# Attention phase, GpSimd queue: a one-element add issued ahead of the copies in the three-way bf16 split and in the value spread

A Trainium2 kernel in raw Bass, reviewed for correctness before it was run.

## The reference

~~~python
import numpy as np
import jax
import jax.numpy as jnp
def _softmax(x, axis=-1):
    return jax.nn.softmax(x, axis=axis)
def _gelu(x):
    return jax.nn.gelu(x, approximate=True)
def _silu(x):
    return jax.nn.silu(x)
def _sigmoid(x):
    return jax.nn.sigmoid(x)
def _layernorm(x, axis=-1, eps=1e-05):
    m = jnp.mean(x, axis=axis, keepdims=True)
    v = jnp.var(x, axis=axis, keepdims=True)
    return (x - m) / jnp.sqrt(v + eps)
def _scatter_add(tgt, idx, src, axis=0):
    return tgt.at[idx].add(src)
def _segment_sum(src, seg, n):
    return jax.ops.segment_sum(src, seg, n)
kernel_name = 'mk_macaron_d2_jaxref_r8_441be5'
def setup_inputs(seed: int=0):
    np.random.seed(seed)
    _w = jnp.asarray
    def _L0_attn_setup():
        import jax, jax.numpy as jnp
        import numpy as np
        DIM = 128
        HEADS = 16
        THS = 0.5
        C = float(np.e) * float(np.sqrt(1.0 / DIM))
        def _pm_c(key, shape):
            return jnp.where(jax.random.bernoulli(key, 0.5, shape), C, -C).astype(jnp.float32)
        key = jax.random.key(seed)
        ks = jax.random.split(key, 7)
        b, n = (2, 256)
        return {'x': jax.random.normal(ks[0], (b, n, DIM), jnp.float32), 'qkv_weight': _pm_c(ks[1], (3 * DIM, DIM)), 'qkv_weight_mask': jax.random.normal(ks[2], (3 * DIM, DIM), jnp.float32), 'out_weight': _pm_c(ks[3], (DIM, DIM)), 'out_weight_mask': jax.random.normal(ks[4], (DIM, DIM), jnp.float32), 'out_bias': _pm_c(ks[5], (DIM,)), 'out_bias_mask': jax.random.normal(ks[6], (DIM,), jnp.float32)}
    _L0_attn_in = _L0_attn_setup()
    def _L0_ffn_setup():
        import jax, jax.numpy as jnp
        import numpy as np
        E = 8
        D = 128
        DO = 128
        R = 64
        H = 32
        B, T = (8, 256)
        key = jax.random.key(seed)
        ks = jax.random.split(key, 12)
        s = lambda k, shape, fan: jax.random.normal(k, shape, jnp.float32) / np.sqrt(fan)
        return {'x': jax.random.normal(ks[0], (B, T, D), jnp.float32), 'W_base': s(ks[1], (D, DO), D), 'b_base': jnp.zeros((DO,), jnp.float32), 'Wd1': s(ks[2], (E, D, H), D), 'bd1': jnp.zeros((E, H), jnp.float32), 'Wd2': s(ks[3], (E, H, D), H), 'bd2': jnp.zeros((E, D), jnp.float32), 'Wa_down': s(ks[4], (E, D, R), D), 'ba_down': jnp.zeros((E, R), jnp.float32), 'Wa_up': s(ks[5], (E, R, DO), R), 'ba_up': jnp.zeros((E, DO), jnp.float32)}
    _L0_ffn_in = _L0_ffn_setup()
    def _L1_attn_setup():
        import jax, jax.numpy as jnp
        import numpy as np
        from jax import lax
        B, L, D, N, DT_RANK = (2, 256, 128, 16, 64)
        def _scan_op(l, r):
            g_l, h_l = l
            g_r, h_r = r
            return (g_l * g_r, g_r * h_l + h_r)
        key = jax.random.key(seed)
        ks = jax.random.split(key, 8)
        x = jax.random.normal(ks[0], (B, L, D), dtype=jnp.float32)
        conv_kernel = jax.random.normal(ks[1], (3, 1, D), dtype=jnp.float32) * (1.0 / np.sqrt(3.0))
        A_log = jnp.log(jnp.repeat(jnp.arange(1, N + 1, dtype=jnp.float32)[None, :], D, axis=0))
        W_bc = jax.random.normal(ks[2], (D, 2 * N), dtype=jnp.float32) * (1.0 / np.sqrt(D))
        b_bc = jnp.zeros((2 * N,), dtype=jnp.float32)
        Dcoeff = jnp.ones((D,), dtype=jnp.float32)
        W_dt = jax.random.normal(ks[3], (D, DT_RANK), dtype=jnp.float32) * (1.0 / np.sqrt(D))
        b_dt = jnp.zeros((DT_RANK,), dtype=jnp.float32)
        W_dtp = jax.random.normal(ks[4], (DT_RANK, D), dtype=jnp.float32) * (1.0 / np.sqrt(DT_RANK))
        u01 = jax.random.uniform(ks[5], (D,), dtype=jnp.float32, minval=0.001, maxval=0.1)
        b_dtp = u01 + jnp.log(1.0 - jnp.exp(-u01))
        return {'x': x, 'conv_kernel': conv_kernel, 'A_log': A_log, 'W_bc': W_bc, 'b_bc': b_bc, 'Dcoeff': Dcoeff, 'W_dt': W_dt, 'b_dt': b_dt, 'W_dtp': W_dtp, 'b_dtp': b_dtp}
    _L1_attn_in = _L1_attn_setup()
    def _L1_ffn_setup():
        import jax, jax.numpy as jnp
        import numpy as np
        H = 128
        I = 4 * H
        E = 8
        K = 2
        B, S = (2, 128)
        STD = 0.02 / np.sqrt(H)
        key = jax.random.key(seed)
        ks = jax.random.split(key, 8)
        x = jax.random.normal(ks[0], (B, S, H), dtype=jnp.float32)
        gate_w = jax.random.normal(ks[1], (H, E), dtype=jnp.float32) * STD
        bias = jnp.zeros((E,), dtype=jnp.float32)
        up_w = jax.random.normal(ks[2], (E, H, I), dtype=jnp.float32) * STD
        up_b = jnp.zeros((E, I), dtype=jnp.float32)
        down_w = jax.random.normal(ks[3], (E, I, H), dtype=jnp.float32) * STD
        down_b = jnp.zeros((E, H), dtype=jnp.float32)
        sw_up = jax.random.normal(ks[4], (H, I), dtype=jnp.float32) * STD
        sb_up = jnp.zeros((I,), dtype=jnp.float32)
        sw_down = jax.random.normal(ks[5], (I, H), dtype=jnp.float32) * STD
        sb_down = jnp.zeros((H,), dtype=jnp.float32)
        return {'x': x, 'gate_w': gate_w, 'bias': bias, 'up_w': up_w, 'up_b': up_b, 'down_w': down_w, 'down_b': down_b, 'sw_up': sw_up, 'sb_up': sb_up, 'sw_down': sw_down, 'sb_down': sb_down}
    _L1_ffn_in = _L1_ffn_setup()
    _d = {'L0_attn_x': _L0_attn_in['x'], 'L0_attn_qkv_weight': _L0_attn_in['qkv_weight'], 'L0_attn_qkv_weight_mask': _L0_attn_in['qkv_weight_mask'], 'L0_attn_out_weight': _L0_attn_in['out_weight'], 'L0_attn_out_weight_mask': _L0_attn_in['out_weight_mask'], 'L0_attn_out_bias': _L0_attn_in['out_bias'], 'L0_attn_out_bias_mask': _L0_attn_in['out_bias_mask'], 'L0_ffn_W_base': _L0_ffn_in['W_base'], 'L0_ffn_b_base': _L0_ffn_in['b_base'], 'L0_ffn_Wd1': _L0_ffn_in['Wd1'], 'L0_ffn_bd1': _L0_ffn_in['bd1'], 'L0_ffn_Wd2': _L0_ffn_in['Wd2'], 'L0_ffn_bd2': _L0_ffn_in['bd2'], 'L0_ffn_Wa_down': _L0_ffn_in['Wa_down'], 'L0_ffn_ba_down': _L0_ffn_in['ba_down'], 'L0_ffn_Wa_up': _L0_ffn_in['Wa_up'], 'L0_ffn_ba_up': _L0_ffn_in['ba_up'], 'L1_attn_conv_kernel': _L1_attn_in['conv_kernel'], 'L1_attn_A_log': _L1_attn_in['A_log'], 'L1_attn_W_bc': _L1_attn_in['W_bc'], 'L1_attn_b_bc': _L1_attn_in['b_bc'], 'L1_attn_Dcoeff': _L1_attn_in['Dcoeff'], 'L1_attn_W_dt': _L1_attn_in['W_dt'], 'L1_attn_b_dt': _L1_attn_in['b_dt'], 'L1_attn_W_dtp': _L1_attn_in['W_dtp'], 'L1_attn_b_dtp': _L1_attn_in['b_dtp'], 'L1_ffn_gate_w': _L1_ffn_in['gate_w'], 'L1_ffn_bias': _L1_ffn_in['bias'], 'L1_ffn_up_w': _L1_ffn_in['up_w'], 'L1_ffn_up_b': _L1_ffn_in['up_b'], 'L1_ffn_down_w': _L1_ffn_in['down_w'], 'L1_ffn_down_b': _L1_ffn_in['down_b'], 'L1_ffn_sw_up': _L1_ffn_in['sw_up'], 'L1_ffn_sb_up': _L1_ffn_in['sb_up'], 'L1_ffn_sw_down': _L1_ffn_in['sw_down'], 'L1_ffn_sb_down': _L1_ffn_in['sb_down']}
    _x0 = _d['L0_attn_x']
    _d['L0_attn_x'] = jax.random.normal(jax.random.fold_in(jax.random.key(seed), 1), (8, 512, 128), dtype=_x0.dtype)
    del _x0
    return _d
def reference(L0_attn_x, L0_attn_qkv_weight, L0_attn_qkv_weight_mask, L0_attn_out_weight, L0_attn_out_weight_mask, L0_attn_out_bias, L0_attn_out_bias_mask, L0_ffn_W_base, L0_ffn_b_base, L0_ffn_Wd1, L0_ffn_bd1, L0_ffn_Wd2, L0_ffn_bd2, L0_ffn_Wa_down, L0_ffn_ba_down, L0_ffn_Wa_up, L0_ffn_ba_up, L1_attn_conv_kernel, L1_attn_A_log, L1_attn_W_bc, L1_attn_b_bc, L1_attn_Dcoeff, L1_attn_W_dt, L1_attn_b_dt, L1_attn_W_dtp, L1_attn_b_dtp, L1_ffn_gate_w, L1_ffn_bias, L1_ffn_up_w, L1_ffn_up_b, L1_ffn_down_w, L1_ffn_down_b, L1_ffn_sw_up, L1_ffn_sb_up, L1_ffn_sw_down, L1_ffn_sb_down):
    def _L0_attn_ref(x, qkv_weight, qkv_weight_mask, out_weight, out_weight_mask, out_bias, out_bias_mask):
        import jax, jax.numpy as jnp
        import numpy as np
        DIM = 128
        HEADS = 16
        THS = 0.5
        C = float(np.e) * float(np.sqrt(1.0 / DIM))
        def _pm_c(key, shape):
            return jnp.where(jax.random.bernoulli(key, 0.5, shape), C, -C).astype(jnp.float32)
        b, n, _ = x.shape
        h, d = (HEADS, DIM // HEADS)
        dt = x.dtype
        g_qkv = (jax.nn.sigmoid(qkv_weight_mask) > THS).astype(dt)
        qkv = jnp.einsum('bnk,ok->bno', x, g_qkv * qkv_weight)
        qkv = qkv.reshape(b, n, 3, h, d)
        q, k, v = (jnp.transpose(qkv[:, :, i], (0, 2, 1, 3)) for i in range(3))
        scale = DIM ** (-0.5)
        dots = jnp.einsum('bhid,bhjd->bhij', q, k) * scale
        attn = jax.nn.softmax(dots, axis=-1)
        out = jnp.einsum('bhij,bhjd->bhid', attn, v)
        out = jnp.transpose(out, (0, 2, 1, 3)).reshape(b, n, h * d)
        g_w = (jax.nn.sigmoid(out_weight_mask) > THS).astype(dt)
        g_b = (jax.nn.sigmoid(out_bias_mask) > THS).astype(dt)
        out = jnp.einsum('bnk,ok->bno', out, g_w * out_weight) + g_b * out_bias
        return out
    def _L0_ffn_ref(x, W_base, b_base, Wd1, bd1, Wd2, bd2, Wa_down, ba_down, Wa_up, ba_up):
        import jax, jax.numpy as jnp
        import numpy as np
        E = 8
        D = 128
        DO = 128
        R = 64
        H = 32
        B, T = (8, 256)
        base = jnp.einsum('btd,do->bto', x, W_base) + b_base
        h = jax.nn.relu(jnp.einsum('btd,edh->ebth', x, Wd1) + bd1[:, None, None, :])
        recon = jnp.einsum('ebth,ehd->ebtd', h, Wd2) + bd2[:, None, None, :]
        losses = jnp.mean((recon - x[None]) ** 2, axis=(2, 3))
        idx = jnp.argmin(losses, axis=0)
        a = jax.nn.relu(jnp.einsum('btd,bdr->btr', x, Wa_down[idx]) + ba_down[idx][:, None, :])
        adapter_out = jnp.einsum('btr,bro->bto', a, Wa_up[idx]) + ba_up[idx][:, None, :]
        return base + adapter_out
    def _L1_attn_ref(x, conv_kernel, A_log, W_bc, b_bc, Dcoeff, W_dt, b_dt, W_dtp, b_dtp):
        import jax, jax.numpy as jnp
        import numpy as np
        from jax import lax
        B, L, D, N, DT_RANK = (2, 256, 128, 16, 64)
        def _scan_op(l, r):
            g_l, h_l = l
            g_r, h_r = r
            return (g_l * g_r, g_r * h_l + h_r)
        u = lax.conv_general_dilated(x, conv_kernel, window_strides=(1,), padding='SAME', dimension_numbers=('NWC', 'WIO', 'NWC'), feature_group_count=D)
        u = jax.nn.silu(u)
        Acoeff = -jnp.exp(A_log)
        BC = u @ W_bc + b_bc
        Bcoeff, Ccoeff = jnp.split(BC, 2, axis=-1)
        dt = (u @ W_dt + b_dt) @ W_dtp + b_dtp
        dt = jnp.log1p(jnp.exp(dt))
        alpha = jnp.exp(jnp.einsum('dn,bld->bldn', Acoeff, dt))
        beta = jnp.einsum('bln,bld,bld->bldn', Bcoeff, x, dt)
        _, hs = lax.associative_scan(_scan_op, (alpha, beta), axis=1)
        y = jnp.einsum('bln,bldn->bld', Ccoeff, hs)
        y = y + x * Dcoeff[None, None, :]
        return y
    def _L1_ffn_ref(x, gate_w, bias, up_w, up_b, down_w, down_b, sw_up, sb_up, sw_down, sb_down):
        import jax, jax.numpy as jnp
        import numpy as np
        H = 128
        I = 4 * H
        E = 8
        K = 2
        B, S = (2, 128)
        STD = 0.02 / np.sqrt(H)
        b, s, h = x.shape
        xf = x.reshape(-1, h)
        T = xf.shape[0]
        scores = jax.nn.sigmoid(xf @ gate_w + bias)
        top_scores, top_idx = jax.lax.top_k(scores, K)
        top_scores = top_scores / (jnp.sum(top_scores, axis=-1, keepdims=True) + 1e-06)
        w = jnp.zeros((T, E), dtype=xf.dtype).at[jnp.arange(T)[:, None], top_idx].add(top_scores)
        up = jnp.einsum('th,ehi->tei', xf, up_w) + up_b
        hact = jax.nn.gelu(up, approximate=False)
        eo = jnp.einsum('tei,eih->teh', hact, down_w) + down_b
        combined = jnp.einsum('teh,te->th', eo * 0.1, w)
        shared = (jax.nn.gelu(xf @ sw_up + sb_up, approximate=False) @ sw_down + sb_down) * 0.1
        out = (shared + combined).reshape(b, s, h)
        out = out / (jnp.max(jnp.abs(out), axis=-1, keepdims=True) + 1e-06)
        return out
    x = L0_attn_x
    x = x + 0.5 * _L0_ffn_ref(_layernorm(x, axis=-1), L0_ffn_W_base, L0_ffn_b_base, L0_ffn_Wd1, L0_ffn_bd1, L0_ffn_Wd2, L0_ffn_bd2, L0_ffn_Wa_down, L0_ffn_ba_down, L0_ffn_Wa_up, L0_ffn_ba_up)
    x = x + _L0_attn_ref(_layernorm(x, axis=-1), L0_attn_qkv_weight, L0_attn_qkv_weight_mask, L0_attn_out_weight, L0_attn_out_weight_mask, L0_attn_out_bias, L0_attn_out_bias_mask)
    x = x + 0.5 * _L0_ffn_ref(_layernorm(x, axis=-1), L0_ffn_W_base, L0_ffn_b_base, L0_ffn_Wd1, L0_ffn_bd1, L0_ffn_Wd2, L0_ffn_bd2, L0_ffn_Wa_down, L0_ffn_ba_down, L0_ffn_Wa_up, L0_ffn_ba_up)
    x = x + 0.5 * _L1_ffn_ref(_layernorm(x, axis=-1), L1_ffn_gate_w, L1_ffn_bias, L1_ffn_up_w, L1_ffn_up_b, L1_ffn_down_w, L1_ffn_down_b, L1_ffn_sw_up, L1_ffn_sb_up, L1_ffn_sw_down, L1_ffn_sb_down)
    x = x + _L1_attn_ref(_layernorm(x, axis=-1), L1_attn_conv_kernel, L1_attn_A_log, L1_attn_W_bc, L1_attn_b_bc, L1_attn_Dcoeff, L1_attn_W_dt, L1_attn_b_dt, L1_attn_W_dtp, L1_attn_b_dtp)
    x = x + 0.5 * _L1_ffn_ref(_layernorm(x, axis=-1), L1_ffn_gate_w, L1_ffn_bias, L1_ffn_up_w, L1_ffn_up_b, L1_ffn_down_w, L1_ffn_down_b, L1_ffn_sw_up, L1_ffn_sb_up, L1_ffn_sw_down, L1_ffn_sb_down)
    return x
_drawn_inputs = setup_inputs
def setup_inputs(seed=0):
    import zlib
    import numpy as np
    out = dict(_drawn_inputs(seed))
    spreads = {'L0_ffn_b_base': (0.0, 0.1),
     'L0_ffn_bd1': (0.0, 0.1),
     'L0_ffn_bd2': (0.0, 0.1),
     'L0_ffn_ba_down': (0.0, 0.1),
     'L0_ffn_ba_up': (0.0, 0.1),
     'L1_attn_b_bc': (0.0, 0.322),
     'L1_attn_Dcoeff': (1.0, 0.2),
     'L1_attn_b_dt': (0.0, 0.8),
     'L1_ffn_bias': (0.0, 0.1),
     'L1_ffn_up_b': (0.0, 0.8),
     'L1_ffn_down_b': (0.0, 0.1),
     'L1_ffn_sb_up': (0.0, 0.8),
     'L1_ffn_sb_down': (0.0, 0.1)}
    factors = {'L1_ffn_up_w': 25.652, 'L1_ffn_down_w': 8.0, 'L1_ffn_sw_up': 8.0, 'L1_ffn_sw_down': 8.0}
    for name, (base, spread) in spreads.items():
        noise = np.random.default_rng([zlib.crc32(name.encode()), seed]).standard_normal(out[name].shape)
        drawn = base * np.exp(spread * noise) if base else spread * noise
        out[name] = jnp.asarray(drawn.astype(out[name].dtype))
    for name, factor in factors.items():
        out[name] = (out[name] * factor).astype(out[name].dtype)
    return out
~~~

## The kernel before

This version passed the check below.

Parts that the change does not touch are left out, as marked.

~~~python
from collections import namedtuple
from contextlib import ExitStack
import concourse.bass as bass
from concourse import mybir
ALU = mybir.AluOpType
ACT = mybir.ActivationFunctionType
AX = mybir.AxisListType
F32 = mybir.dt.float32
BF16 = mybir.dt.bfloat16
P = 128
NB, L, D = 8, 512, 128
NC = L // P
EPS = 1e-5
def record(**named):
    return namedtuple("Record", named)(**named)
def over_sequences(eng, step):
    step(0, None, 0)
    with eng.Fori(0, NB // 2 - 1) as i:
        step(2 * i + 1, 2 * i, 1)
        step(2 * i + 2, 2 * i + 1, 0)
    step(NB - 1, NB - 2, 1)
    step(None, NB - 1, 0)
# ... lines 23 to 33 left out
def set_up(block, g, ins, sem):
# ... lines 35 to 41 left out
    def _(pool):
        pool.memset(g.identf[:, :], 0.0).then_inc(made, 1)
        pool.memset(g.onesf[:, :], 1.0)
        pool.memset(g.neghalf[:, :, :], -0.5).then_inc(made, 1)
        pool.wait_ge(made, 2)
        pool.affine_select(out=g.identf[:, :], in_=g.identf[:, :], compare_op=ALU.not_equal, fill=1.0,
# ... lines 48 to 72 left out
def take_rstd(pool, g, step, ready, others=None):
    pool.wait_ge(step, 3)
    pool.tensor_tensor(g.rstd[:, 0, :], g.ln_u[:, 0, :], g.neghalf[:, 0, :], ALU.pow).then_inc(ready, 1)
    if others is not None:
        others()
    pool.tensor_tensor(g.rstd[:, 1:NB, :], g.ln_u[:, 1:NB, :], g.neghalf[:, 1:NB, :], ALU.pow).then_inc(ready, NB - 1)
def normalise(dve, g, b, out, rstd_ready):
    dve.wait_ge(rstd_ready, b + 1)
# ... lines 81 to 85 left out
HALF = E0 // 2
WSEL = R0 + D + 1
BIAS_ROWS = 96
LOSSCOL = P + D + 1
def adapter_weights(block, ctx, nc, g, w, ins, sem):
# ... lines 91 to 98 left out
    w2 = ctx.enter_context(nc.sbuf_tensor("aw_w2", [P, 2, D], F32))
    w2T = ctx.enter_context(nc.sbuf_tensor("aw_w2T", [P, 2, P], F32))
    block_mask = ctx.enter_context(nc.sbuf_tensor("aw_block", [P, HALF, H0], F32))
    base_row = ctx.enter_context(nc.sbuf_tensor("aw_base", [1, D], F32))
    base_at = ctx.enter_context(nc.sbuf_tensor("aw_base_at", [R0 + 1, D], F32))
    junk = ctx.enter_context(nc.sbuf_tensor("aw_junk", [P, E0], F32))
    bd1 = ctx.enter_context(nc.sbuf_tensor("aw_bd1", [BIAS_ROWS, E0 * H0], F32))
    bd1_rest = ctx.enter_context(nc.sbuf_tensor("aw_bd1_rest", [64, E0 * H0], F32))
    pT = ctx.enter_context(nc.psum_tensor("aw_pT", [P, 2, 512], F32))
    pW = ctx.enter_context(nc.psum_tensor("aw_pW", [P, 2, 512], F32))
    pB = ctx.enter_context(nc.psum_tensor("aw_pB", [P, 2, 512], F32))
# ... lines 110 to 192 left out
def adapter_ffn(nc, g, w, sem, tag):
# ... lines 194 to 197 left out
    with ExitStack() as ctx:
        def sb(name, shape):
            return ctx.enter_context(nc.sbuf_tensor(f"{tag}_{name}", shape, F32))
        def ps(name, shape):
            return ctx.enter_context(nc.psum_tensor(f"{tag}_{name}", shape, F32))
# ... lines 203 to 266 left out
                              start=True, stop=True).then_inc(s.a_done, 1)
                if new is not None:
                    for c in range(NC):
                        last = pe.matmul(pS[:, 0:1], hx[par][:, c, x_cols], hx[par][:, c, one_col],
                                         start=(c == 0), stop=(c == NC - 1))
                    last.then_inc(s.gram_done, 1)
                if old is not None:
                    pe.wait_ge(s.a_ready, old + 1)
                    pe.wait_ge(s.y_free, old + 1)
                    for c in range(NC):
                        pe.matmul(pY[:, c, :], xT[1 - par][:, c * P:(c + 1) * P], w.wbase[:, :],
                                  start=True, stop=False)
                        last = pe.matmul(pY[:, c, :], aT[1 - par][:, c * P:(c + 1) * P],
                                         picked[1 - par][0:R0 + 1, R0:R0 + D], start=False, stop=True)
                    last.then_inc(s.y_done, 1)
                if new is not None:
                    pe.wait_ge(s.score_ready, new + 1)
                    pe.matmul(pS[:, E0:2 * E0], g.onesf[:, :], score[:, :], start=True, stop=True
                              ).then_inc(s.loss_done, 1)
            transpose(0, 0)
            over_steps(pe, step)
        @block.scalar
        def _(act):
            def copy_transposed(b, par):
                act.wait_ge(s.xT_done, b + 1)
                act.copy(xT[par][:, :], pT[:, :, :].rearrange("p c t -> p (c t)")).then_inc(s.xT_ready, 1)
            def step(new, old, par):
                if new is not None:
                    for q in range(2):
                        act.wait_ge(s.h_done, 2 * new + q + 1)
                        for half in range(2):
                            last = act.activation(hx[par][:, 2 * q:2 * q + 2, h_cols[half]],
                                                  pH[q][:, :, half * P:(half + 1) * P], ACT.Relu)
                        last.then_inc(s.h_ready, 1)
                if old is not None:
                    act.wait_ge(s.a_done, old + 1)
                    act.activation(aT[1 - par][0:R0, :], pA[0:R0, :], ACT.Relu,
                                   bias=picked[1 - par][0:R0, R0 + D:WSEL]).then_inc(s.a_ready, 1)
                if has_next(new, 1):
                    if old is not None:
                        act.wait_ge(s.y_done, old + 1)
                    copy_transposed(new + 1, 1 - par)
            copy_transposed(0, 0)
            over_steps(act, step)
        @block.vector
        def _(dve):
            score_chain = Chain(dve, s.score, 3)
            pick_chain = Chain(dve, s.pick, 3 + E0 - 1)
            def norm(b, par):
                normalise(dve, g, b, hx[par][:, :, x_cols], s.rstd).then_inc(s.xn_ready, 1)
            def step(new, old, par):
                if new is not None:
                    dve.wait_ge(s.gram_done, new + 1)
                    score_chain.begin(new)
                    for half in range(2):
                        dve.tensor_tensor_reduce(junk[:, half, :], pG[half][:, 0:LOSSCOL], w.loss[:, half, :], 1.0,
                                                 0.0, ALU.mult, ALU.add, part[:, half:half + 1])
                    score_chain.link(dve.scalar_tensor_tensor(out=score[:, :], in0=w.b2_slope[:, :],
                                                              scalar=pS[:, 0:1], in1=w.b2_const[:, :],
                                                              op0=ALU.mult, op1=ALU.add))
                    score_chain.link(dve.scalar_tensor_tensor(out=score[:, :], in0=w.expert_mask[:, 0, :],
                                                              scalar=part[:, 0:1], in1=score[:, :],
                                                              op0=ALU.mult, op1=ALU.add))
                    dve.scalar_tensor_tensor(out=score[:, :], in0=w.expert_mask[:, 1, :], scalar=part[:, 1:2],
                                             in1=score[:, :], op0=ALU.mult, op1=ALU.add).then_inc(s.score_ready, 1)
                    if has_next(new, 2):
                        norm(new + 2, par)
                    dve.wait_ge(s.loss_done, new + 1)
                    pick_chain.begin(new)
                    loss = pS[:, E0:2 * E0]
                    score_chain.link(dve.tensor_reduce(small[:, 0, 0:1], loss, AX.X, ALU.min))
                    score_chain.end()
                    pick_chain.link(dve.scalar_tensor_tensor(out=small[:, 1, :], in0=loss, scalar=small[:, 0, 0:1],
                                                             in1=w.down_count[:, :], op0=ALU.is_equal, op1=ALU.mult))
                    pick_chain.link(dve.tensor_reduce(small[:, 0, 1:2], small[:, 1, :], AX.X, ALU.min))
                    pick_chain.link(dve.tensor_scalar(small[:, 2, :], w.down_count[:, :], small[:, 0, 1:2], None,
                                                      ALU.is_equal))
                    out = picked[par][:, :]
                    for e in range(E0):
                        if e == 0:
                            ins = dve.tensor_scalar(out, w.sel[:, e, :], small[:, 2, e:e + 1], None, ALU.mult)
                        else:
                            ins = dve.scalar_tensor_tensor(out=out, in0=w.sel[:, e, :], scalar=small[:, 2, e:e + 1],
                                                           in1=out, op0=ALU.mult, op1=ALU.add)
                        if e < E0 - 1:
                            pick_chain.link(ins)
                    pick_chain.end()
                    ins.then_inc(s.adapter_ready, 1)
                if old is not None:
                    dve.wait_ge(s.y_done, old + 1)
                    x = g.X[:, old]
                    dve.scalar_tensor_tensor(out=x, in0=pY[:, :, :], scalar=0.5, in1=x, op0=ALU.mult, op1=ALU.add
                                             ).then_inc(s.y_free, 1)
                    take_stats(dve, g, old, s.y_free, old + 2)
            dve.sem_inc(s.y_free, 1)
            take_variance(dve, g, s.var)
            dve.wait_ge(s.ones, 1)
            norm(0, 0)
            norm(1, 1)
            over_steps(dve, step)
NH, DH = 16, D // 16
GROUPS, GH = 4, 4
PAIRS = NH // 2
SCALE = float(D) ** -0.5
Q_PARTS = (0, 0, 0, 1, 1, 2)
K_PARTS = (0, 1, 2, 0, 1, 0)
STACK = len(Q_PARTS) * DH
LOAD_COUNT = 16 * 4
VW = 32
def attention_weights(block, ctx, nc, g, w, ins, sem):
    ld = sem("tw_loaded")
    mk = sem("tw_masked")
    tr = sem("tw_transposed")
    cp = sem("tw_copied")
    def sb(name, shape):
        return ctx.enter_context(nc.sbuf_tensor(name, shape, F32))
    wt, mask, masked = sb("tw_w", [P, 4, D]), sb("tw_m", [P, 4, D]), sb("tw_masked_w", [P, 4, D])
    bias, bias_mask = sb("tw_b", [P, D]), sb("tw_bm", [P, D])
    pT = ctx.enter_context(nc.psum_tensor("tw_pT", [P, 4, P], F32))
    @block.sync
    def _(sp):
        for dst, qkv, out in ((wt, "L0_attn_qkv_weight", "L0_attn_out_weight"),
                              (mask, "L0_attn_qkv_weight_mask", "L0_attn_out_weight_mask")):
            sp.dma_start(dst[:, 0:3, :], ins[qkv].rearrange("(j o) k -> o j k", o=P)).then_inc(ld, 16)
            sp.dma_start(dst[:, 3, :], ins[out]).then_inc(ld, 16)
        sp.dma_start(bias[:, :], ins["L0_attn_out_bias"].rearrange("(a o) -> a o", a=1).broadcast_to([P, D])
                     ).then_inc(ld, 16)
        sp.dma_start(bias_mask[:, :], ins["L0_attn_out_bias_mask"].rearrange("(a o) -> a o", a=1).broadcast_to([P, D])
                     ).then_inc(ld, 16)
    @block.vector
    def _(dve):
        dve.wait_ge(ld, 96)
        dve.scalar_tensor_tensor(out=masked[:, :, :], in0=mask[:, :, :], scalar=0.0, in1=wt[:, :, :],
                                 op0=ALU.is_gt, op1=ALU.mult).then_inc(mk, 1)
        dve.scalar_tensor_tensor(out=w.bo[:, :], in0=bias_mask[:, :], scalar=0.0, in1=bias[:, :],
                                 op0=ALU.is_gt, op1=ALU.mult)
        dve.wait_ge(tr, 1)
        dve.tensor_copy(w.wT[:, :, :], pT[:, :, :]).then_inc(cp, 1)
    @block.tensor
    def _(pe):
        pe.wait_ge(mk, 1)
        for j in range(4):
            last = pe.transpose(pT[:, j, :], masked[:, j, :], g.identf[:, :])
        last.then_inc(tr, 1)
ORDER = (1, 3, 0, 2)
MS_ROWS = 3 * GH
Z_PLAN = [("xT", "next", 0, "mid"), ("q", "next", 1, "mid"), ("max1", "seq", 1, "end"), ("k", "next", 2, "mid"),
          ("out3", "prev", 2, "end"), ("v", "next", 3, "mid"), ("oT", "prev", 4, "mid"), ("max2", "seq", 5, "end"),
          ("y", "prev", 6, "mid"), ("out0", "seq", 6, "end"), ("max3", "seq", 9, "end"), ("out1", "seq", 10, "mid"),
          ("max0", "next", 13, "end"), ("out2", "seq", 14, "mid")]
Z_HEAD = ["xT", "q", "k", "v", "max0"]
RING_BANKS = 3
def ring_plan(prev, seq, nxt):
    who = {"prev": prev, "seq": seq, "next": nxt}
    missing_first = sum(whose == "prev" for _, whose, _, _ in Z_PLAN)
    missing_last = sum(whose == "next" for _, whose, _, _ in Z_PLAN)
    if seq is None:
        number = len(Z_HEAD) + NB * len(Z_PLAN) - missing_first - missing_last
        use = 0
    else:
        number = len(Z_HEAD) if prev is None else seq * len(Z_PLAN) + (len(Z_HEAD) - missing_first)
        use = len(Z_HEAD)
    events = {(slot, place): (event, who[whose]) for event, whose, slot, place in Z_PLAN if who[whose] is not None}
    at, uses = {}, []
    for slot in range(16):
        for key in ((slot, 0), (slot, 1), (slot, "mid"), (slot, 2), (slot, 3), (slot, "end")):
            if key in events:
                at[key] = events[key] + (number, use % RING_BANKS)
                number = number + 1
            elif seq is not None and key[1] in range(GH):
                at[key] = use % RING_BANKS
            else:
                continue
            use += 1
    return at
def attention(nc, g, w, sem):
    s = record(**{n: sem(f"at_{n}") for n in (
        "var", "rstd", "xn_ready", "x_biased", "z_done", "q_ready", "k_ready", "q_step", "k_step", "q_split", "k_split",
        "q_out", "k_out", "v_ready", "va_in", "st_done", "exp_done", "pv_done", "o_free", "ao_ready", "x_done",
        "mx_done", "mx_free", "m_step", "m_split", "ms_ready", "rden", "xT_ready", "oT_ready", "ones")})
    load_in = [sem(f"at_load{i}") for i in range(GROUPS)]
    m_in = [sem(f"at_m_in{i}") for i in range(GROUPS)]
    M_COUNT = 16 * GH
    q_dram = nc.dram_tensor("q_stack", (NH, len(Q_PARTS), DH, L), BF16, kind="Internal").ap()
    k_dram = nc.dram_tensor("k_stack", (NH, len(K_PARTS), DH, L), BF16, kind="Internal").ap()
    with ExitStack() as ctx:
        def sb(name, shape, dt=F32):
            return ctx.enter_context(nc.sbuf_tensor(f"at_{name}", shape, dt))
        def ps(name, shape):
            return ctx.enter_context(nc.psum_tensor(f"at_{name}", shape, F32))
        xn = sb("xn", [P, NC, D])
        xT = sb("xT", [P, L])
        q32, k32 = sb("q32", [P, L]), sb("k32", [P, L])
        qs, ks = sb("qs", [P, 3, L], BF16), sb("ks", [P, 3, L], BF16)
        qr, kr = sb("qr", [P, L]), sb("kr", [P, L])
        qq, kk = sb("qq", [P, PAIRS, L], BF16), sb("kk", [P, PAIRS, L], BF16)
        vt = sb("vt", [P, NC, D])
        va = sb("va", [P, NC, NH, VW])
        probs = sb("probs", [P, 2 * GH, L])
        nm = [sb(f"nm{i}", [P, NC, GH]) for i in range(2)]
        nr = sb("nr", [P, NC, GH])
        nmp = [sb(f"nmp{i}", [P, NC, GH, 3], BF16) for i in range(2)]
        ms = [sb(f"ms{i}", [MS_ROWS, L], BF16) for i in range(2)]
        os = sb("os", [P, L])
        rden = sb("rden", [P, NC, GH])
        ao = sb("ao", [P, NC, D])
        oT = sb("oT", [P, L])
        mx = [ps(f"mx{i}", [P, 2, L]) for i in range(2)]
        po = ps("po", [P, L])
        ring = [ps(f"ring{i}", [P, L]) for i in range(RING_BANKS)]
        ring3 = [bank[:, :].rearrange("p (c d) -> p c d", c=NC) for bank in ring]
        block = ctx.enter_context(nc.Block())
        def rows(h, n):
            return slice(64 * (h % 2), 64 * (h % 2) + n)
        def max_at(slot, seq, nxt):
            group = slot // 4 + 2
            mseq, group = (seq, group) if group < GROUPS else (nxt, group - GROUPS)
            return mseq, group * 2 + slot % 4 // 2, slot % 2
        def max_number(mseq, pair, half, parity):
            return 32 * mseq + 4 * pair + 2 * half + parity
        def over_all(eng, iteration):
            iteration(None, 0, 1)
            with eng.Fori(1, NB - 2) as b:
                iteration(b - 1, b, b + 1)
            iteration(NB - 3, NB - 2, NB - 1)
            iteration(NB - 2, NB - 1, None)
            iteration(NB - 1, None, None)
        def follows(nxt):
            return nxt is not None and not (isinstance(nxt, int) and nxt == NB - 1)
        @block.gpsimd
        def _(pool):
            k_chain, q_chain = Chain(pool, s.k_step, 3), Chain(pool, s.q_step, 3)
            m_chain = Chain(pool, s.m_step, 3)
            def split(chain, n, whole, rest, part):
                chain.begin(n)
                chain.link(pool.tensor_copy(part(0), whole))
                chain.link(pool.tensor_tensor(rest, whole, part(0), ALU.subtract))
                chain.link(pool.tensor_copy(part(1), rest))
                chain.end()
                return pool.tensor_tensor(part(2), rest, part(1), ALU.subtract)
            def split_q(seq):
                pool.wait_ge(s.q_ready, seq + 1)
                if not isinstance(seq, int) or seq > 0:
                    pool.wait_ge(load_in[GROUPS - 1], LOAD_COUNT * seq)
                    pool.wait_ge(s.q_out, 96 * seq)
                split(q_chain, seq, q32[:, :], qr[:, :], lambda i: qs[:, i, :]).then_inc(s.q_split, 1)
            def split_k(seq):
                pool.wait_ge(s.k_ready, seq + 1)
                if not isinstance(seq, int) or seq > 0:
                    pool.wait_ge(s.k_out, 96 * seq)
                split(k_chain, seq, k32[:, :], kr[:, :], lambda i: ks[:, i, :]).then_inc(s.k_split, 1)
            def split_max(seq, group):
                n = GROUPS * seq + group
                pool.wait_ge(s.mx_free, 32 * seq + 8 * (group + 1))
                if not isinstance(n, int) or n > 1:
                    pool.wait_ge(s.ms_ready, n - 1)
                parts = nmp[group % 2]
                split(m_chain, n, nm[group % 2][:, :, :], nr[:, :, :], lambda i: parts[:, :, :, i]
                      ).then_inc(s.m_split, 1)
            def spread_values(seq, group):
                pool.wait_ge(s.v_ready, seq + 1)
                if not isinstance(seq, int) or seq > 0:
                    pool.wait_ge(s.pv_done, (seq - 1) * 16 + 4 * group + 4)
                heads = slice(group * GH, (group + 1) * GH)
                pool.tensor_copy(
                    va[:, :, heads, 0:DH], vt[:, :, group * GH * DH:(group + 1) * GH * DH].rearrange(
                        "p c (h d) -> p c h d", h=GH)).then_inc(s.va_in, 1)
            def add_bias(seq):
                pool.wait_ge(s.xn_ready, seq + 1)
                pool.tensor_tensor(g.X[:, seq, :, :], g.X[:, seq, :, :],
                                   w.bo[:, :].unsqueeze(1).broadcast_to([P, NC, D]), ALU.add).then_inc(s.x_biased, 1)
            def iteration(prev, seq, nxt):
                if seq is None:
                    return
                split_max(seq, 1)
                if prev is not None:
                    spread_values(seq, 3)
                if nxt is not None:
                    split_q(nxt)
                    split_k(nxt)
                split_max(seq, 2)
                if nxt is not None:
                    add_bias(nxt)
                    spread_values(nxt, 0)
                split_max(seq, 3)
                if nxt is not None:
                    spread_values(nxt, 1)
                    split_max(nxt, 0)
                    spread_values(nxt, 2)
            def head():
                pool.memset(kk[:, :, :], 1.0).then_inc(s.ones, 1)
                split_q(0)
                split_k(0)
                pool.memset(va[:, :, :, :], 0.0).then_inc(s.ones, 1)
                pool.wait_ge(s.ones, 2)
                pool.memset(va[:, :, :, DH:DH + 1], 1.0).then_inc(s.ones, 1)
            take_rstd(pool, g, s.var, s.rstd, head)
            pool.wait_ge(s.ones, 3)
            for group in range(GROUPS):
                spread_values(0, group)
            add_bias(0)
            split_max(0, 0)
            over_all(pool, iteration)
        @block.sync
        def _(sp):
            sp.wait_ge(s.ones, 1)
            def write_stacks(seq):
                for parts, ready, dram, order, out in ((qs, s.q_split, q_dram, Q_PARTS, s.q_out),
                                                       (ks, s.k_split, k_dram, K_PARTS, s.k_out)):
                    sp.wait_ge(ready, seq + 1)
                    for row, part in enumerate(order):
                        sp.dma_start(dram[:, row], parts[:, part, :]).then_inc(out, 16)
            def load(seq, group):
                if not isinstance(seq, int) or seq > 0:
                    sp.wait_ge(s.st_done, 64 * seq + 16 * (group + 1) - 64)
                if group == 0:
                    sp.wait_ge(s.q_out, 96 * seq + 96)
                    sp.wait_ge(s.k_out, 96 * seq + 96)
                pairs = slice(group * 2, group * 2 + 2)
                for dst, dram in ((qq, q_dram), (kk, k_dram)):
                    src = dram.rearrange("(p x) s d i -> x (s d) p i", x=2)
                    for half in range(2):
                        sp.dma_start(dst[64 * half:64 * half + STACK, pairs, :], src[half, :, pairs, :]
                                     ).then_inc(load_in[group], 16)
            def add_max(seq, group):
                sp.wait_ge(s.ms_ready, GROUPS * seq + group + 1)
                for h4 in range(GH):
                    at = 64 * (h4 % 2) + STACK
                    sp.dma_start(qq[at:at + 3, 2 * group + h4 // 2, :], ms[group % 2][3 * h4:3 * h4 + 3, :]
                                 ).then_inc(m_in[group], 16)
            def iteration(prev, seq, nxt):
                if seq is None:
                    return
                if prev is not None:
                    load(seq, 3)
                add_max(seq, 1)
                if nxt is not None:
                    write_stacks(nxt)
                add_max(seq, 2)
                if nxt is not None:
                    load(nxt, 0)
                add_max(seq, 3)
                if nxt is not None:
                    load(nxt, 1)
                    add_max(nxt, 0)
                    load(nxt, 2)
            write_stacks(0)
            for group in range(GROUPS):
                load(0, group)
            add_max(0, 0)
            over_all(sp, iteration)
        @block.tensor
        def _(pe):
            def wait_read(use):
                kind, seq = use[0], use[1]
                if kind == "st":
                    pe.wait_ge(s.exp_done, 64 * seq + use[2] + 1)
                    return
                name, n = kind.rstrip("0123"), seq + 1
                if kind != name:
                    n = seq * GROUPS + int(kind[-1]) + 1
                read = {"xT": s.xT_ready, "q": s.q_ready, "k": s.k_ready, "v": s.v_ready, "max": s.ms_ready,
                        "out": s.ao_ready, "oT": s.oT_ready, "y": s.x_done}[name]
                pe.wait_ge(read, n)
            def take_bank(history, use):
                if len(history) >= RING_BANKS:
                    wait_read(history[-RING_BANKS])
                history.append(use)
            def z_event(event, seq, bank, history):
                z, z3 = ring[bank], ring3[bank]
                if event == "xT":
                    pe.wait_ge(s.xn_ready, seq + 1)
                elif event == "q":
                    pe.wait_ge(s.xT_ready, seq + 1)
                elif event.startswith("max"):
                    pe.wait_ge(s.m_split, GROUPS * seq + int(event[3]) + 1)
                elif event.startswith("out"):
                    pe.wait_ge(s.o_free, GROUPS * seq + int(event[3]) + 1)
                elif event == "oT":
                    pe.wait_ge(s.ao_ready, GROUPS * seq + GROUPS)
                elif event == "y":
                    pe.wait_ge(s.oT_ready, seq + 1)
                take_bank(history, (event, seq))
                if event in ("q", "k"):
                    last = pe.matmul(z[:, :], w.wT[:, "qk".index(event), :], xT[:, :], start=True, stop=True)
                else:
                    for c in range(NC):
                        if event == "xT":
                            last = pe.transpose(z3[:, c, :], xn[:, c, :], g.identf[:, :])
                        elif event == "v":
                            last = pe.matmul(z3[:, c, :], xT[:, c * P:(c + 1) * P], w.wT[:, 2, :],
                                             start=True, stop=True)
                        elif event.startswith("max"):
                            last = pe.matmul(z3[0:MS_ROWS, c, :],
                                             nmp[int(event[3]) % 2][:, c, :, :].rearrange("p h s -> p (h s)"),
                                             g.identb[:, :], start=True, stop=True)
                        elif event.startswith("out"):
                            last = pe.transpose(z3[:, c, :], os[:, c * P:(c + 1) * P], g.identf[:, :])
                        elif event == "oT":
                            last = pe.transpose(z3[:, c, :], ao[:, c, :], g.identf[:, :])
                        elif event == "y":
                            last = pe.matmul(z3[:, c, :], oT[:, c * P:(c + 1) * P], w.wT[:, 3, :],
                                             start=True, stop=True)
                last.then_inc(s.z_done, 1)
            def max_scores(mseq, pair, half, parity, c):
                n = max_number(mseq, pair, half, parity)
                if c == 0:
                    if pair % 2 == 0 and half == 0 and parity == 0:
                        pe.wait_ge(load_in[pair // 2], LOAD_COUNT * (mseq + 1))
                    if not isinstance(n, int) or n > 1:
                        pe.wait_ge(s.mx_free, n - 1)
                q_at = (2 * half + c) * P
                last = pe.matmul(mx[parity][:, c, :], qq[rows(parity, STACK), pair, q_at:q_at + P],
                                 kk[rows(parity, STACK), pair, :], start=True, stop=True)
                if c == 1:
                    last.then_inc(s.mx_done, 1)
            def scores(seq, slot, j, bank, history):
                group, tile = slot // 4, slot % 4
                h = group * GH + ORDER[j]
                if tile == 0 and j == 0:
                    pe.wait_ge(m_in[group], M_COUNT * (seq + 1))
                take_bank(history, ("st", seq, 4 * slot + j))
                pe.matmul(ring[bank][:, :], kk[rows(h, STACK + 3), h // 2, tile * P:(tile + 1) * P],
                          qq[rows(h, STACK + 3), h // 2, :], start=True, stop=True).then_inc(s.st_done, 1)
            def values(seq, slot):
                group, tile = slot // 4, slot % 4
                pe.wait_ge(s.exp_done, 64 * seq + 4 * slot + 4)
                if tile == 0:
                    pe.wait_ge(s.va_in, GROUPS * seq + group + 1)
                    if not (isinstance(seq, int) and seq == 0 and group == 0):
                        pe.wait_ge(s.o_free, GROUPS * seq + group)
                for h4 in range(GH):
                    last = pe.matmul(po[VW * h4:VW * (h4 + 1), :], va[:, tile, group * GH + h4, :],
                                     probs[:, (slot % 2) * GH + h4, :], start=(tile == 0), stop=(tile == 3),
                                     skip_group_check=True)
                last.then_inc(s.pv_done, 1)
            def iteration(prev, seq, nxt):
                at = ring_plan(prev, seq, nxt)
                if prev is None:
                    history = [(event, 0) for event in Z_HEAD]
                else:
                    history = [("st", prev, 64 - RING_BANKS + i) for i in range(RING_BANKS)]
                for slot in range(16):
                    m_seq, pair, half = max_at(slot, seq, nxt)
                    for parity in range(2):
                        for c in range(2):
                            if m_seq is not None:
                                max_scores(m_seq, pair, half, parity, c)
                            if seq is not None:
                                j = 2 * parity + c
                                scores(seq, slot, j, at[slot, j], history)
                        if parity == 0 and (slot, "mid") in at:
                            event, whose, _, bank = at[slot, "mid"]
                            z_event(event, whose, bank, history)
                    if slot > 0 and seq is not None:
                        values(seq, slot - 1)
                    elif slot == 0 and prev is not None:
                        values(prev, 15)
                    if (slot, "end") in at:
                        event, whose, _, bank = at[slot, "end"]
                        z_event(event, whose, bank, history)
            history = []
            for place, event in enumerate(Z_HEAD):
                if event == "max0":
                    for pair in range(GH):
# ... lines 732 to 851 left out
NI = I1 // P
NT = NB * NC
COUNT_AT = 2
LOADS = 16 * 4
BIG = 3.0e38
COMBINE = 0.1
def moe_ffn(nc, g, ins, sem, tag, ahead=None, out=None):
# ... lines 859 to 864 left out
    with ExitStack() as ctx:
        def sb(name, shape, dt=F32, to=ctx):
            return to.enter_context(nc.sbuf_tensor(f"{tag}_{name}", shape, dt))
        def ps(name, shape, to):
            return to.enter_context(nc.psum_tensor(f"{tag}_{name}", shape, F32))
# ... lines 870 to 1171 left out
NS = 16
RT = 64
RING = 4
LEAD = 3
QROWS = 32
# ... lines 1177 to 1210 left out
def selective_scan(nc, g, q, sem, tag):
# ... lines 1212 to 1217 left out
    with ExitStack() as ctx:
        def sb(name, shape, dt=F32):
            return ctx.enter_context(nc.sbuf_tensor(f"{tag}_{name}", shape, dt))
        def ps(name, shape):
            return ctx.enter_context(nc.psum_tensor(f"{tag}_{name}", shape, F32))
# ... lines 1223 to 1437 left out
def macaron(nc, ins, out):
    with ExitStack() as ctx:
        def sb(name, shape, dt=F32):
            return ctx.enter_context(nc.sbuf_tensor(name, shape, dt))
        taken = []
        def sem(name):
            taken.append(nc.alloc_semaphore(name=name))
            return taken[-1]
        g = record(
            X=sb("X", [P, NB, NC, D]), mean=sb("mean", [P, NB, NC]), rstd=sb("rstd", [P, NB, NC]),
            ln_t=sb("ln_t", [P, NB, NC]), ln_u=sb("ln_u", [P, NB, NC]), bn6=sb("bn6", [P, NB, NC, 6]),
            carrier=sb("carrier", [P, NB, 1]), consts_made=sem("consts_made"), identf=sb("identf", [P, P]),
            onesf=sb("onesf", [P, P]), identb=sb("identb", [P, P], BF16), neghalf=sb("neghalf", [P, NB, NC]))
        w = record(
            wd1=sb("wd1", [P, E0, H0]), bd1_parts=sb("bd1_parts", [BIAS_ROWS, E0 * H0], BF16),
# ... lines 1453 to 1472 left out
_INS = ['L0_attn_x', 'L0_attn_qkv_weight', 'L0_attn_qkv_weight_mask', 'L0_attn_out_weight', 'L0_attn_out_weight_mask',
# ... lines 1474 to 1478 left out
_OUTS = [((NB, L, D), 'float32')]
def kernel(**inputs):
# ... lines 1481 to 1486 left out
    for name in _INS:
        a = _np.ascontiguousarray(inputs[name])
        arrays[f"in_{name}_dram"] = a
        ins[name] = nc.dram_tensor(f"in_{name}_dram", a.shape, _mybir.dt.from_np(a.dtype), kind="ExternalInput").ap()
    shape, dtype = _OUTS[0]
    out = nc.dram_tensor("out_0_dram", shape, _mybir.dt.from_np(_np.dtype(dtype)), kind="ExternalOutput").ap()
# ... lines 1493 to 1496 left out
~~~

## The change

The GpSimd program of the attention phase splits q, k and the row maxima into three bf16 parts and spreads the value heads into `va`. This version puts a tiny add, `hold()`, in front of each of the plain copies in those two routines, so that a copy enters the engine behind a short two-input instruction and not directly behind a semaphore wait. The add reads a constant and writes a scratch cell, `held`, that nothing reads. The arithmetic of the phase and its semaphore protocol stay as they were.

~~~diff
--- before.py
+++ after.py
@@ -463,8 +463,9 @@
         vt = sb("vt", [P, NC, D])
         va = sb("va", [P, NC, NH, VW])
         probs = sb("probs", [P, 2 * GH, L])
         nm = [sb(f"nm{i}", [P, NC, GH]) for i in range(2)]
+        held = sb("held", [1, 1])
         nr = sb("nr", [P, NC, GH])
         nmp = [sb(f"nmp{i}", [P, NC, GH, 3], BF16) for i in range(2)]
         ms = [sb(f"ms{i}", [MS_ROWS, L], BF16) for i in range(2)]
         os = sb("os", [P, L])
@@ -496,12 +497,16 @@
         @block.gpsimd
         def _(pool):
             k_chain, q_chain = Chain(pool, s.k_step, 3), Chain(pool, s.q_step, 3)
             m_chain = Chain(pool, s.m_step, 3)
+            def hold():
+                pool.tensor_tensor(held[:, :], g.neghalf[0:1, 0, 0:1], g.neghalf[0:1, 0, 0:1], ALU.add)
             def split(chain, n, whole, rest, part):
                 chain.begin(n)
+                hold()
                 chain.link(pool.tensor_copy(part(0), whole))
                 chain.link(pool.tensor_tensor(rest, whole, part(0), ALU.subtract))
+                hold()
                 chain.link(pool.tensor_copy(part(1), rest))
                 chain.end()
                 return pool.tensor_tensor(part(2), rest, part(1), ALU.subtract)
             def split_q(seq):
@@ -527,8 +532,9 @@
                 pool.wait_ge(s.v_ready, seq + 1)
                 if not isinstance(seq, int) or seq > 0:
                     pool.wait_ge(s.pv_done, (seq - 1) * 16 + 4 * group + 4)
                 heads = slice(group * GH, (group + 1) * GH)
+                hold()
                 pool.tensor_copy(
                     va[:, :, heads, 0:DH], vt[:, :, group * GH * DH:(group + 1) * GH * DH].rearrange(
                         "p c (h d) -> p c h d", h=GH)).then_inc(s.va_in, 1)
             def add_bias(seq):
~~~

## The check

The check is the build for the chip, then a run in the instruction-level simulator with its race detector on. The run must end, and the outputs must be finite and agree with the reference within bounds. The ways it can end:

A. it passes
B. a data race: two accesses to the same memory (SBUF, PSUM or DRAM) that nothing orders, a PSUM bank conflict among them
C. a semaphore race: a wait that different increments can meet, or an increment or clear that is not ordered with a wait and can change what the wait sees
D. deadlock or hang: instructions wait on each other for ever, whether the build finds the cycle, the simulator stops, or the run times out
E. NaN or inf turns up in an output or on the way
F. wrong values: finite, but they differ from the reference by more than the check allows
G. a read of memory that was never written or still holds another tile's data, or an access out of bounds
H. the build refuses the kernel: no space, an operand or instruction that the hardware rules do not allow, or a check of the builder such as low-precision accumulation
I. the chip stops the program with an error

## The review, before the run

**What the change touches.** There is one new SBUF tensor, `held = sb("held", [1, 1])`, and one new Pool instruction, issued from three places. It reads `g.neghalf[0:1, 0, 0:1]` and writes `held[:, :]`. It has no `then_inc`, and no wait is added.

**Operands and space: safe.** `neghalf` is `[P, NB, NC]`, so the slice is `[1, 1]`, fp32, starting at partition 0, and it matches `held`. Both operands are in SBUF, so Pool may use them. Four bytes per partition do not endanger the SBUF budget.

**Read of `neghalf`: safe.** `set_up` fills it with `pool.memset(g.neghalf[:, :, :], -0.5).then_inc(made, 1)`, followed by `pool.wait_ge(made, 2)`. `take_rstd` already reads it on the same engine. No later write to it is visible.

**Semaphore counts: safe.** `split` still makes three `chain.link` calls against `Chain(pool, s.k_step, 3)` and its two siblings. `va_in`, `q_split`, `k_split` and `m_split` rise exactly as before. No wait-for edge is added, so no cycle can appear.

**Values: safe.** `held` gets -1.0 every time and has no reader.

**Writes to `held` against each other: the doubtful place.** Every call writes the same four bytes, so each consecutive pair is a write after a write on Pool. Program order is not enough for dependent work in this kernel. `Chain` exists to put a semaphore between dependent instructions of one engine.

- Inside `split`, the first and second `hold()` have two linked instructions between them. The wait on a later Pool completion covers the earlier hold if Pool completes in order. The kernel already relies on that for `nr`: the last subtract of one split reads it, and the next split overwrites it after link 1.
- From the second `hold()` of a split to the next call, the third link's wait lies between. This is equally covered.
- `spread_values` has no link. At start-up, `for group in range(GROUPS): spread_values(0, group)` issues hold, copy, hold, copy, four times. The only wait between them is `pool.wait_ge(s.v_ready, seq + 1)`, already met at 1 for groups 1 to 3. The `pv_done` wait is skipped for `seq == 0`. Nothing observes completion of hold k, or of the copy behind it, before hold k+1 writes. The `va_in` increments are waited on by PE, not by Pool.
- The pattern recurs in each trip. `spread_values(seq, 3)` is followed by `split_q(nxt)`, whose waits (`q_ready`, `load_in`, `q_out`) concern other, earlier work. `spread_values(nxt, 0)` is followed by `split_max(seq, 3)`, which waits on `mx_free` and `ms_ready`.

Physically the cell lies in partition 0, served by one Q7 core in FIFO order, and the value is constant, so silicon would not care. The question is whether the detector excuses write after write on one engine.

The unchanged code suggests that it does not. `pool.memset(va[:, :, :, :], 0.0).then_inc(s.ones, 1)` is followed by `pool.wait_ge(s.ones, 2)` before the memset of column `DH`, which is a pure write-after-write pair on Pool. The adapter's scratch is `junk[:, half, :]`, one slot per half, although its contents are thrown away. No visible unsynchronised rewrite of one location on Pool or VectorE argues the other way, but many lines are hidden.

**Existing buffers.** `va`, `qs`, `ks`, `nmp`, `nr` and `qr` keep their order, since only a preceding instruction was added. The last Pool work in the phase is a split with a link after its last hold, so `held` is not in flight at the end.

**Least trusted:** `hold()` in `spread_values`, in the four back-to-back start-up calls. A separate cell per call, or an increment and wait on the hold, would remove the doubt.

Chances: A 37%, B 56%, C 1%, D 1%, E 0.5%, F 1%, G 1%, H 2%, I 0.5%.

Forecast: B.

## The result

The version failed with a data race.

~~~text
RaceCondition: Single-core race (core 0)
WRITE(at_held) without proper synchronization with prior op WRITE(at_held) which is Pool instruction #45, but this WRITE is only synchronized with Pool instructions through #43.
Prior Instruction I-1233 :  PL TensorTensor wait:S[at_v_ready]>=1 out=[dt.float32@at_held_set:[[1, 1], [1, 1]]] in=[dt.float32@neghalf_set:[[32, 1], [1, 1]], dt.float32@neghalf_set:[[32, 1], [1, 1]]] op=AluOpType.add 
Current Instruction I-1236 :  PL TensorTensor wait:S[at_v_ready]>=1 out=[dt.float32@at_held_set:[[1, 1], [1, 1]]] in=[dt.float32@neghalf_set:[[32, 1], [1, 1]], dt.float32@neghalf_set:[[32, 1], [1, 1]]] op=AluOpType.add 
~~~

## The repair

A later version passed the same check. Against the failing version:

~~~diff
--- before.py
+++ after.py
@@ -437,19 +437,19 @@
                 at[key] = use % RING_BANKS
             else:
                 continue
             use += 1
     return at
 def attention(nc, g, w, sem):
     s = record(**{n: sem(f"at_{n}") for n in (
         "var", "rstd", "xn_ready", "x_biased", "z_done", "q_ready", "k_ready", "q_step", "k_step", "q_split", "k_split",
         "q_out", "k_out", "v_ready", "va_in", "st_done", "exp_done", "pv_done", "o_free", "ao_ready", "x_done",
-        "mx_done", "mx_free", "m_step", "m_split", "ms_ready", "rden", "xT_ready", "oT_ready", "ones")})
+        "mx_done", "mx_free", "m_step", "m_split", "ms_ready", "rden", "xT_ready", "oT_ready", "ones", "copies")})
     load_in = [sem(f"at_load{i}") for i in range(GROUPS)]
     m_in = [sem(f"at_m_in{i}") for i in range(GROUPS)]
     M_COUNT = 16 * GH
     q_dram = nc.dram_tensor("q_stack", (NH, len(Q_PARTS), DH, L), BF16, kind="Internal").ap()
     k_dram = nc.dram_tensor("k_stack", (NH, len(K_PARTS), DH, L), BF16, kind="Internal").ap()
     with ExitStack() as ctx:
         def sb(name, shape, dt=F32):
             return ctx.enter_context(nc.sbuf_tensor(f"at_{name}", shape, dt))
         def ps(name, shape):
@@ -458,19 +458,18 @@
         xT = sb("xT", [P, L])
         q32, k32 = sb("q32", [P, L]), sb("k32", [P, L])
         qs, ks = sb("qs", [P, 3, L], BF16), sb("ks", [P, 3, L], BF16)
         qr, kr = sb("qr", [P, L]), sb("kr", [P, L])
         qq, kk = sb("qq", [P, PAIRS, L], BF16), sb("kk", [P, PAIRS, L], BF16)
         vt = sb("vt", [P, NC, D])
         va = sb("va", [P, NC, NH, VW])
         probs = sb("probs", [P, 2 * GH, L])
         nm = [sb(f"nm{i}", [P, NC, GH]) for i in range(2)]
-        held = sb("held", [1, 1])
         nr = sb("nr", [P, NC, GH])
         nmp = [sb(f"nmp{i}", [P, NC, GH, 3], BF16) for i in range(2)]
         ms = [sb(f"ms{i}", [MS_ROWS, L], BF16) for i in range(2)]
         os = sb("os", [P, L])
         rden = sb("rden", [P, NC, GH])
         ao = sb("ao", [P, NC, D])
         oT = sb("oT", [P, L])
         mx = [ps(f"mx{i}", [P, 2, L]) for i in range(2)]
         po = ps("po", [P, L])
@@ -493,19 +492,19 @@
             iteration(NB - 2, NB - 1, None)
             iteration(NB - 1, None, None)
         def follows(nxt):
             return nxt is not None and not (isinstance(nxt, int) and nxt == NB - 1)
         @block.gpsimd
         def _(pool):
             k_chain, q_chain = Chain(pool, s.k_step, 3), Chain(pool, s.q_step, 3)
             m_chain = Chain(pool, s.m_step, 3)
             def hold():
-                pool.tensor_tensor(held[:, :], g.neghalf[0:1, 0, 0:1], g.neghalf[0:1, 0, 0:1], ALU.add)
+                pool.sem_inc(s.copies, 1)
             def split(chain, n, whole, rest, part):
                 chain.begin(n)
                 hold()
                 chain.link(pool.tensor_copy(part(0), whole))
                 chain.link(pool.tensor_tensor(rest, whole, part(0), ALU.subtract))
                 hold()
                 chain.link(pool.tensor_copy(part(1), rest))
                 chain.end()
                 return pool.tensor_tensor(part(2), rest, part(1), ALU.subtract)
~~~

## Which parts matter

Each of these was run through the same check:

- only the part of the repair at lines 446 to 446 (from `"mx_done", "mx_free", "m_step", "m_split", "ms_ready", "rden", "xT_rea`) of the failing version: failed with a data race, as before
- the repair without its part at lines 467 to 467 (from `held = sb("held", [1, 1])`) of the failing version: passed the check

## Why

**The fault.** `hold()` writes one shared scratch cell, `pool.tensor_tensor(held[:, :], ...)`, with no increment on it. Every call writes the same `[1, 1]` tensor, so each pair of successive calls is a write after a write. Such a pair passes the check only if a wait on the Pool engine that shows the earlier write complete, or an explicit drain, lies between the two.

Inside `split` the chain appears to give that wait, though the body of `Chain` is left out: `chain.link` separates the two holds, and a later link separates the second hold from whatever follows. In `spread_values` there is none. The call waits on `s.v_ready`, issues the hold, then issues the copy with `.then_inc(s.va_in, 1)`. In the code shown, Pool never waits on `va_in`; the PE waits on it in `values`.

**Placing the message.** Both printed instructions carry `wait:S[at_v_ready]>=1`. That value means `seq == 0`. The first iteration has `prev` None, so it skips `spread_values(seq, 3)`, and its `nxt` calls wait for 2. Only the start-up loop `for group in range(GROUPS): spread_values(0, group)` is left.

The Pool order just before that loop is:
- the memset `va[:, :, :, DH:DH + 1]`, which raises `ones` to 3;
- the second `pow` of `take_rstd`;
- `pool.wait_ge(s.ones, 3)`;
- the hold of group 0.

If the hold of group 0 is #45 and waits are not numbered, the `pow` is #44 and the memset is #43. That is exactly the point through which the tool says Pool is synchronised. The race is therefore the hold of group 1 against the hold of group 0. The `v_ready` wait is already met, and `pv_done` is skipped for `seq == 0`, so nothing between them covers #45. The numbering is counted backwards from the message, because the absolute count depends on lines left out.

Four earlier holds, two each in `split_q(0)` and `split_k(0)`, precede this pair in the Pool program and drew no report. That agrees with the chain ordering them.

**The repair.** The body of `hold()` becomes `pool.sem_inc(s.copies, 1)`. It writes no SBUF, so the conflicting write no longer exists. This is a cure and not a mask, but it cures by removing the write, not by ordering it.

- The entry `"copies"` in the semaphore record is needed for `s.copies` to exist. Adding it alone changed nothing: that run failed with a data race as before.
- Deleting `held = sb("held", [1, 1])` has nothing to do with the cure. The repair without that part passed, so an unused tensor is harmless.
- The new body without the new record entry was not run. By the code shown, `s.copies` would then be missing from the record.

**What is not settled.** The tool reported one pair. Whether later pairs would also be reported is not shown, for example the hold of `spread_values(seq, 3)` against the first hold of `split_q(nxt)`. A separate cell per call, or an increment and wait on each hold, was not run. Nor is it shown whether `sem_inc` has the same effect on the timing of the copies as the add did. No wait on `copies` appears in the code shown.

## On a chip

Probably only the checker objects: every call writes the same -1.0 into a cell that nothing reads. The code shows this, and the Trainium skill's GPSIMD Engine Reference has each Q7 core own its own 16 partitions, so every write to this partition-0 cell falls to the same core. No run on a chip is shown.

## The review in hindsight

The forecast was right, and the pair the tool reported lies among the four start-up calls it named as least trusted. The deciding step was to walk the Pool queue at start-up: "hold, copy, hold, copy, four times", with the only wait `v_ready` "already met at 1 for groups 1 to 3" and `pv_done` skipped for `seq == 0`. It also separated these calls from the holds in `split`, which the chain covers.

The remaining question was whether the detector excuses two writes of one engine. The review judged that from the unchanged code, as a likelihood: the memset of `va`, then `pool.wait_ge(s.ones, 2)`, then the memset of column `DH`. That is fair evidence, since no read is involved, but it does not prove that the detector demanded the wait.

One supporting argument was weaker. The two slots of `junk` on VectorE show only that two adjacent writes were kept apart; they do not show that the detector demanded it.

The claim that the "pattern recurs in each trip" is neither confirmed nor refuted, because only the start-up pair was reported.

## What to carry to other kernels

When an instruction is added only for its side effect on timing, check its scratch output like any other buffer: for this check, two writes of one cell from one engine other than TensorE need an observed completion between them, even if nothing reads the cell. Look at every call site, because one site may sit inside a semaphore chain while another has only waits that are already met. An instruction that writes no memory has no scratch output to check, as in the passing repair; a bare semaphore increment like the one used there does not by itself show complete any earlier engine work that the engine has not already waited for or drained.
